# A change to a kernel

A Trainium2 kernel in Tile. Each change is traced through the code before it is run; then its result is given, and at the end why.

## The inputs

From the reference program:

~~~python
kernel_name = 'mk_gnn_ffn_d2_gnn_r8_2711c7'
~~~

The reference program's inputs, by name, type and shape:

~~~text
x: float32 [12500, 256]
src: int32 [212500]
dst: int32 [212500]
L0_gnn_W: float32 [256, 256]
L0_gnn_att_src: float32 [4, 64]
L0_gnn_att_dst: float32 [4, 64]
L0_gnn_bias: float32 [256]
L0_ffn_Wr: float32 [256, 8]
L0_ffn_br: float32 [8]
L0_ffn_W1: float32 [8, 256, 256]
L0_ffn_b1: float32 [8, 256]
L0_ffn_g1: float32 [8, 256]
L0_ffn_be1: float32 [8, 256]
L0_ffn_m1: float32 [8, 256]
L0_ffn_v1: float32 [8, 256]
L0_ffn_W2: float32 [8, 256, 256]
L0_ffn_b2: float32 [8, 256]
L0_ffn_g2: float32 [8, 256]
L0_ffn_be2: float32 [8, 256]
L0_ffn_m2: float32 [8, 256]
L0_ffn_v2: float32 [8, 256]
L0_ffn_Wo: float32 [8, 256, 256]
L0_ffn_bo: float32 [8, 256]
L1_gnn_W: float32 [256, 256]
L1_gnn_att_src: float32 [8, 32]
L1_gnn_att_dst: float32 [8, 32]
L1_gnn_bias: float32 [256]
L1_gnn_gamma: float32 [256]
L1_gnn_beta: float32 [256]
L1_ffn_W_gat: float32 [256, 16]
L1_ffn_att_src: float32 [4, 4]
L1_ffn_att_dst: float32 [4, 4]
L1_ffn_b_gat: float32 [16]
L1_ffn_ln_gamma: float32 [16]
L1_ffn_ln_beta: float32 [16]
L1_ffn_W1: float32 [4, 256, 512]
L1_ffn_b1: float32 [4, 512]
L1_ffn_W2: float32 [4, 512, 256]
L1_ffn_b2: float32 [4, 256]
L1_ffn_edge_index: int32 [2, 131072]
~~~

## The kernel

This version passes the check below. Parts that the changes do not touch are left out, as marked.

~~~python
from contextlib import ExitStack
import concourse.bass as bass
import concourse.tile as tile
from concourse import mybir
from concourse.bass import ds
F32 = mybir.dt.float32
F32R = mybir.dt.float32r
BF16 = mybir.dt.bfloat16
I32 = mybir.dt.int32
AF = mybir.ActivationFunctionType
ALU = mybir.AluOpType
AX = mybir.AxisListType
PSUM = bass.MemoryType.PSUM
DRAM = bass.MemoryType.DRAM
N = 12500
D = 256
P = 128
NT = 125
NTILE = N // NT
NPAIR = NTILE // 2
E0 = 212500
R0, C0 = 125, 1700
EG = 131072
RG, CG = 128, 1024
T0 = 18
TG = 17
NTG = 66
NTH = 104
FP = 64
BP = 2560
# ... lines 31 to 33 left out
def window(ap, dims):
    return bass.AP(ap.tensor, ap.offset, dims, runtime_checks=ap.runtime_checks)
class Graph:
    def __init__(self, H, W, T, E, blk, nblk):
        self.H, self.W, self.T, self.E = H, W, T, E
        self.C = W // H
        self.ROW = W + 2 * H
        self.blk, self.nblk = blk, nblk
        self.eps_den = None
# ... lines 43 to 45 left out
def _build(ctx, tc, nc, d, out, stop, force_slow):
    v, s, pe, gp, sy = nc.vector, nc.scalar, nc.tensor, nc.gpsimd, nc.sync
    s.preload_act_table_set("natural_log_exp_and_others")
    cp = ctx.enter_context(tc.tile_pool(name="const", bufs=1))
    dr = ctx.enter_context(tc.tile_pool(name="dram", bufs=1, space=DRAM))
    g0 = Graph(4, D, T0, E0, SB0, E0 // SB0)
    g1 = Graph(8, D, T0, E0, SB0, E0 // SB0)
    g2 = Graph(4, 16, TG, EG, SBG, EG // SBG)
    g0.tab = dr.tile([N, g0.ROW], F32, name="tab0")
    g1.tab = dr.tile([N, g1.ROW], F32, name="tab1")
    g2.tab = dr.tile([N, g2.ROW], F32, name="tab2")
    g0.srcp = g1.srcp = dr.tile([E0 + BP], I32, name="srcp0")
    g0.dlp = g1.dlp = dr.tile([FP + E0 + BP], BF16, name="dlp0")
    g2.srcp = dr.tile([EG + BP], I32, name="srcp2")
    g2.dlp = dr.tile([FP + EG + BP], BF16, name="dlp2")
# ... lines 61 to 63 left out
    g2.dsti = dst2
    x2d = dr.tile([N, D], F32, name="x2d")
    x3d = dr.tile([N, D], F32, name="x3d")
# ... lines 67 to 69 left out
    ident = cp.tile([P, P], F32, name="ident")
    anti = cp.tile([P, P], F32, name="anti")
    identb = cp.tile([P, P], BF16, name="identb")
# ... lines 73 to 75 left out
    gp.iota(iorow_i, pattern=[[1, P]], base=0, channel_multiplier=0)
    gp.iota(iocol_i, pattern=[[1, 1]], base=0, channel_multiplier=1)
# ... lines 78 to 101 left out
    def attw(pool, g, name, w, asrc, adst):
        H, W = g.H, g.W
        wc = pool.tile([P, 2, g.ROW], F32, name=f"wc{name}")
        sy.dma_start(wc[:, :, 0:W], w.rearrange("(k p) c -> p k c", p=P))
        with tc.tile_pool(name=f"attw{name}", bufs=1) as tp:
# ... lines 107 to 109 left out
            for k in range(2):
                for q in range(2):
                    pr = tp.tile([P, W], F32, name=f"pr{k}{q}")
# ... lines 113 to 117 left out
    def pads(g, pp):
        pi = pp.tile([P, BP // P], I32, name="pi")
        pb = pp.tile([P, FP], BF16, name="pb")
# ... lines 121 to 135 left out
    def row_starts(g, pp, pps, df, rows, cols, nt, name):
# ... lines 137 to 140 left out
        pr = pps.tile([P, 512], F32, name="mm")
# ... lines 142 to 156 left out
        pr2 = pps.tile([P, 512], F32, name="mm")
# ... lines 158 to 166 left out
        mx = pp.tile([1, 2], F32, name="mx")
# ... lines 168 to 175 left out
    with tc.tile_pool(name="pre0", bufs=1) as pp, tc.tile_pool(name="pre0p", bufs=1, space=PSUM) as pps:
# ... lines 177 to 203 left out
    g2.rpi = cp.tile([1, NTH], I32, name="rpi2")
    def sort_steps(pp, pps):
# ... lines 206 to 223 left out
        cur = [ka, kb]
# ... lines 225 to 236 left out
                pt = pps.tile([P, 512], F32, name="mm")
# ... lines 238 to 286 left out
    def rstd_of(sp, var, eps, name):
        sh = list(var.shape)
        vp = sp.tile(sh, F32, name=f"vp{name}")
        v.tensor_scalar(vp, var, eps, None, ALU.add)
        y = sp.tile(sh, F32, name=f"ry{name}")
        s.activation(y, vp, AF.Ln)
        s.activation(y, y, AF.Exp, scale=-0.5)
        t = sp.tile(sh, F32, name=f"rt{name}")
        if sh[1] == 1:
            v.scalar_tensor_tensor(t, y, vp, y, ALU.mult, ALU.mult)
        else:
            v.tensor_tensor(t, y, vp, ALU.mult)
            v.tensor_tensor(t, t, y, ALU.mult)
        v.tensor_scalar(t, t, -0.5, 1.5, ALU.mult, ALU.add)
        v.tensor_tensor(y, y, t, ALU.mult)
        return y
    def layernorm(sp, xt, name):
        n = xt.shape[0]
        st = sp.tile([n, 6], F32, name=f"bst{name}")
        v.bn_stats(st, xt)
        mv = sp.tile([n, 2], F32, name=f"bmv{name}")
        v.bn_aggr(mv, st)
        y = rstd_of(sp, mv[:, 1:2], 1e-5, name)
        xn = sp.tile([n, D], F32, name=f"xn{name}")
        v.tensor_scalar(xn, xt, mv[:, 0:1], y, ALU.subtract, ALU.mult)
        return xn
    def turned(pm, xn):
        pt = pm.tile([P, 2, NT], F32, name="mm")
        for k in range(2):
            pe.transpose(pt[:, k, :], xn[:, k * P : (k + 1) * P], ident[:NT, :NT])
        return pt
    def table(sp, pm, g, wc, xT, i):
        pt = pm.tile([P, 512], F32, name="mm")
        for k in range(2):
            pe.matmul(pt[:NT, : g.ROW], xT[:, k, :], wc[:, k, :], start=(k == 0), stop=(k == 1))
        row = sp.tile([NT, g.ROW], F32, name="row", bufs=1)
        s.copy(row, pt[:NT, : g.ROW])
        sy.dma_start(g.tab[ds(i * NT, NT), :], row)
    def load_own(sp, g, i, bufs=None, name="own"):
        own = sp.tile([NT, g.ROW], F32, name=name, bufs=bufs)
# ... lines 327 to 339 stand in the diff
            self.Q = [k.tile([P, 2, H, T], F32, name=f"Q{q}") for q in range(2)]
            self.z = [k.tile([P, 3 * H], F32, name=f"z{q}") for q in range(2)]
            self.fz = [k.tile([P, 3 * H], BF16, name=f"fz{q}") for q in range(2)]
            self.S = [k.tile([2 * H, P + 1], F32, name=f"S{q}") for q in range(2)]
            for q in range(2):
                v.memset(self.Q[q], NEG)
                v.memset(self.z[q], 0.0)
                v.memset(self.fz[q], 0.0)
                v.memset(self.S[q], NEG)
# ... lines 349 to 355 stand in the diff
            if self.next == len(self.chunks):
                return
            i, q = self.chunks[self.next]
            self.next += 1
            if q == 0:
                self.m[i] = self.pre(i)
            m, g = self.m[i], self.g
            H, T, W = g.H, g.T, g.W
            t0, n = self.cols[q]
            R = self.r.tile([P, self.ch, g.ROW], F32, name="R")
            for t in range(n):
                gp.indirect_dma_start(
                    out=R[:, t, :], out_offset=None, in_=g.tab[:, :],
                    in_offset=bass.IndirectOffsetOnAxis(ap=m["idx"][:, t0 + t : t0 + t + 1], axis=0))
            asc = m["asc"]
            s.copy(asc[:, 0, :, t0 : t0 + n], R[:, 0:n, W : W + H].rearrange("p t h -> p h t"))
# ... lines 372 to 377 stand in the diff
            par = i % 2
            m = dict(i=i, R=[])
            idx = w.tile([P, T + 1], I32, name="idx", bufs=3)
            v.tensor_copy(idx[0:1, T : T + 1], g.rpi[0:1, i : i + 1])
            st = sy.value_load(idx[0:1, T : T + 1], min_val=0, max_val=g.E)
            sy.dma_start(idx[:, 0:T], g.srcp[ds(st, P * T)].rearrange("(p t) -> p t", t=T))
            dlw = w.tile([P, T + 2], BF16, name="dlw")
# ... lines 385 to 391 stand in the diff
            v.tensor_copy(prs[:, 0, :], a)
            v.tensor_tensor(r1, a, prs[:, 0, :], ALU.subtract)
            v.tensor_copy(prs[:, 1, :], r1)
            v.tensor_tensor(prs[:, 2, :], r1, prs[:, 1, :], ALU.subtract)
            oht = drow.rearrange("p (e t) -> p e t", t=T)
            v.tensor_scalar(oht, oht, iocol[:NT, par : par + 1], None, ALU.is_equal)
            aos = w.tile([P, 2, H, T], F32, name="aos")
            if self.wide:
                ao = self.pm.tile([P, 512], F32, name="mm")
                ao = ao[:, : T * 6 * H].rearrange("p (t q a) -> p t q a", t=T, q=3)
                for t in range(T):
                    pe.matmul(ao[:, t], oht[:, :, t], prs, start=True, stop=True)
                av = [ao[:, :, q, :].rearrange("p t (a h) -> p a h t", a=2) for q in range(3)]
                s.copy(aos, av[0])
                for q in (1, 2):
                    for a2 in range(2):
                        v.tensor_tensor(aos[:, a2], aos[:, a2], av[q][:, a2], ALU.add)
            else:
                ao = self.pm.tile([P, 512], F32, name="mm")
                ao = ao[:, : T * 2 * H].rearrange("p (t a) -> p t a", t=T)
                for t in range(T):
                    for q in range(3):
                        pe.matmul(ao[:, t, :], oht[:, :, t], prs[:, q, :], start=(q == 0), stop=(q == 2))
                s.copy(aos, ao.rearrange("p t (a h) -> p a h t", a=2))
            nb = w.tile([P, T + 1], F32, name="nb")
            v.tensor_tensor(nb, dlw[:, 1 : T + 2], dlw[:, 0 : T + 1], ALU.not_equal)
            v.tensor_scalar(nb, nb, NEG, None, ALU.mult)
            nbm = w.tile([P, T], F32, name="nbm")
            v.tensor_scalar(nbm, nb[:, 0:T], -1.0, NEG, ALU.mult, ALU.add)
            Q, fz = self.Q[par], self.fz[par]
            v.tensor_copy(Q[:, 0, :, 1:T], nb[:, 1:T].unsqueeze(1).to_broadcast([P, H, T - 1]))
            v.tensor_copy(Q[:, 1, :, 1:T], nb[:, T - 1 : 0 : -1].unsqueeze(1).to_broadcast([P, H, T - 1]))
            fm = w.tile([P, 2, T], F32, name="fm")
            v.tensor_tensor_scan(fm[:, 0, :], nb[:, 0:T], zeros[:, :T], 0.0, ALU.add, ALU.min)
            v.tensor_tensor_scan(fm[:, 1, :], nb[:, T:0:-1], zeros[:, :T], 0.0, ALU.add, ALU.min)
            ib = w.tile([P, 1], F32, name="ib")
            v.tensor_reduce(ib, nb[:, 1:T], AX.X, ALU.min)
            v.tensor_tensor(
                fz.rearrange("p (a h) -> p a h", h=H)[:, 0:3:2, :],
                nb[:, 0 : T + 1 : T].unsqueeze(2).to_broadcast([P, 2, H]),
                ib.unsqueeze(2).to_broadcast([P, 2, H]), ALU.add)
            pc = self.pc.tile([P, 2 * P + 2 * H], F32, name="pc")
            pe.matmul(pc[: 2 * H, 0:P], fz[:, 0 : 2 * H], identb, start=True, stop=False)
            pe.matmul(pc[: 2 * H, 0:P], fz[:, H : 3 * H], antib, start=False, stop=True)
            fs = w.tile([2 * H, P], BF16, name="fs")
            s.copy(fs, pc[: 2 * H, 0:P])
            es = w.tile([P, H, T], F32, name="es")
            v.tensor_tensor(es, aos[:, 0], aos[:, 1], ALU.add)
# ... lines 440 to 446 stand in the diff
            H, T, W, ROW = g.H, g.T, g.W, g.ROW
            par = m["i"] % 2
            Q, z, S = self.Q[par], self.z[par], self.S[par]
            aos, fm, fs, pc, es, asc = (m[k] for k in ("aos", "fm", "fs", "pc", "es", "asc"))
            v.tensor_copy(asc[:, 1], asc[:, 0, :, ::-1])
            sc = w.tile([P, 2, H, T], F32, name="sc")
            v.tensor_tensor_scan(
                sc.rearrange("p a h t -> p (a h t)"), Q.rearrange("p a h t -> p (a h t)"),
                asc.rearrange("p a h t -> p (a h t)"), NEG, ALU.add, ALU.max)
            v.tensor_copy(z.rearrange("p (a h) -> p a h", h=H)[:, 0:3:2, :], sc[:, :, :, T - 1])
            pe.matmul(pc[: 2 * H, P : 2 * P], z[:, 0 : 2 * H], ident, start=True, stop=False)
            pe.matmul(pc[: 2 * H, P : 2 * P], z[:, H : 3 * H], anti, start=False, stop=True)
            v.tensor_tensor_scan(S[:, 1 : P + 1], fs, pc[: 2 * H, P : 2 * P], NEG, ALU.add, ALU.max)
            srv = w.tile([2 * H, P], F32, name="srv")
            s.copy(srv, S[:, P - 1 :: -1])
# ... lines 462 to 468 stand in the diff
            v.tensor_tensor(sc, sc, e2, ALU.max)
            seg = w.tile([P, H, T], F32, name="seg")
            v.tensor_tensor(seg, sc[:, 0], sc[:, 1, :, ::-1], ALU.max)
            v.tensor_tensor(seg, seg, aos[:, 0], ALU.max)
            v.tensor_tensor(seg, seg, aos[:, 1], ALU.add)
            v.scalar_tensor_tensor(seg, seg, 0.2, seg, ALU.mult, ALU.max)
            v.tensor_tensor(e2[:, 0], asc[:, 0], aos[:, 1], ALU.add)
# ... lines 476 to 499 stand in the diff
                for t in range(n):
                    pe.matmul(U[:NT], oh[:, t, :], R[:, t, :], start=(t0 + t == 0), stop=(t0 + t == T - 1))
                self.gather()
                yield
            return U[:NT], m["own"]
    class SlowPools:
        def __init__(self, c):
            self.w = c.enter_context(tc.tile_pool(name="sw", bufs=1))
            self.p = c.enter_context(tc.tile_pool(name="sp", bufs=1, space=PSUM))
            k = c.enter_context(tc.tile_pool(name="sk", bufs=1))
            self.base = k.tile([P, 1], F32, name="base")
    def slow_ranges(g, c, name):
        k = c.enter_context(tc.tile_pool(name="srk", bufs=1))
        rng = k.tile([1, 2 * NTH], I32, name=f"rng{name}")
        nb, blk = g.nblk, g.blk
        rows = R0 if g is not g2 else RG
        per = nb // rows
        with tc.tile_pool(name="sr", bufs=1) as pp, tc.tile_pool(name="srp", bufs=1, space=PSUM) as pps:
            di = pp.tile([rows, per, blk], I32, name="di")
# ... lines 519 to 521 left out
            for q, op in enumerate((ALU.max, ALU.min)):
                bm = pp.tile([rows, per], F32, name=f"bm{q}")
                v.tensor_reduce(bm, df, AX.X, op)
                sy.dma_start(bmm[q, 0:nb].rearrange("(p a) -> p a", a=per), bm)
            b1 = pp.tile([NTH, nb], F32, name="b1")
            b2 = pp.tile([NTH, nb], F32, name="b2")
# ... lines 528 to 544 left out
            for q in range(2):
                pr = pps.tile([1, NTH], F32, name="pr")
# ... lines 547 to 549 left out
    def agg_slow(sl, g, i, rng, own):
        H, W, ROW, C, B = g.H, g.W, g.ROW, g.C, g.blk
# ... lines 552 to 556 left out
        acc = w.tile([NT, ROW], F32, name="acc")
        v.memset(acc, 0.0)
        def block(e):
# ... lines 560 to 563 left out
            R = w.tile([B, ROW], F32, name="sR")
# ... lines 565 to 570 left out
            oh = w.tile([B, NT], F32, name="soh")
            v.tensor_scalar(oh, iorow[:B, :NT], rel, None, ALU.is_equal)
            return R, oh
        with tc.For_i(lo, hi, 1) as e:
            R, oh = block(e)
            ohm = w.tile([B, NT], F32, name="ohm")
            v.tensor_scalar(ohm, oh, -NEG, NEG, ALU.mult, ALU.add)
            for h in range(H):
                X = w.tile([B, NT], F32, name="X")
# ... lines 580 to 582 left out
                mx = w.tile([NT, 1], F32, name="smx")
# ... lines 584 to 591 left out
        es = w.tile([NT, H], F32, name="es")
# ... lines 593 to 595 left out
        s.activation(acc[:, W + H : ROW], es, AF.Exp)
        with tc.For_i(lo, hi, 1) as e:
            R, oh = block(e)
            pt = sl.p.tile([NT, B], F32, name="px")
            pe.transpose(pt, oh, ident[:B, :B])
            ohT = w.tile([NT, B], F32, name="ohT")
            v.tensor_copy(ohT, pt)
            pa = sl.p.tile([B, 2 * H], F32, name="pa")
            pe.matmul(pa, ohT, adm, start=True, stop=True)
            ee = w.tile([B, H], F32, name="ee")
            v.tensor_tensor(ee, R[:, W : W + H], pa[:, 0:H], ALU.add)
            v.scalar_tensor_tensor(ee, ee, 0.2, ee, ALU.mult, ALU.max)
            v.tensor_tensor(ee, ee, pa[:, H : 2 * H], ALU.subtract)
            v.tensor_scalar(ee, ee, 0.0, None, ALU.min)
            s.activation(R[:, W : W + H], ee, AF.Exp)
            Rh = R[:, 0:W].rearrange("p (h c) -> p h c", h=H)
            v.tensor_tensor(Rh, Rh, R[:, W : W + H].unsqueeze(2).to_broadcast([B, H, C]), ALU.mult)
            pu = sl.p.tile([NT, W + H], F32, name="spu")
            pe.matmul(pu, oh, R[:, 0 : W + H], start=True, stop=True)
            v.tensor_tensor(acc[:, 0 : W + H], acc[:, 0 : W + H], pu, ALU.add)
        return acc
    def normalised(sp, g, U, own, y=None):
        H, W, ROW, C = g.H, g.W, g.ROW, g.C
        dw = sp.tile([NT, 2 * H], F32, name="dw")
        s.copy(dw, U[:, W:ROW])
        ws = sp.tile([NT, H], F32, name="ws")
# ... lines 622 to 629 stand in the diff
        yv = y.rearrange("p (h c) -> p h c", h=H)
        v.tensor_tensor(yv, own[:, 0:W].rearrange("p (h c) -> p h c", h=H), ws.unsqueeze(2).to_broadcast([NT, H, C]), ALU.mult)
        v.tensor_tensor(y, y, U[:, 0:W], ALU.add)
        v.tensor_tensor(yv, yv, tot.unsqueeze(2).to_broadcast([NT, H, C]), ALU.mult)
        return y
    def split(eng, hi, lo, x):
        s.copy(hi, x)
        eng.tensor_tensor(lo, x, hi, ALU.subtract)
    def mm3(ps, wh, wl, xh, xl, first, last):
        pe.matmul(ps, wh, xh, start=first, stop=False)
        pe.matmul(ps, wh, xl, start=False, stop=False)
        pe.matmul(ps, wl, xh, start=False, stop=last)
    E8 = 8
    wA = ctx.enter_context(ExitStack())
    wp = wA.enter_context(tc.tile_pool(name="wp", bufs=1))
    WF = []
    for n in ("W1", "W2", "Wo"):
        WF.append((wp.tile([P, E8, 2, D], F32R, name=f"{n}h"), wp.tile([P, E8, 2, D], F32R, name=f"{n}l")))
    Wrh = wp.tile([P, 2, E8], F32R, name="Wrh")
    Wrl = wp.tile([P, 2, E8], F32R, name="Wrl")
    bo = wp.tile([E8, D], F32, name="bo")
    sy.dma_start(bo, d["L0_ffn_bo"])
    bias0 = bcast(wp, "bias0", d["L0_gnn_bias"], D)
# ... lines 653 to 655 left out
    with ExitStack() as c0:
        k0 = c0.enter_context(tc.tile_pool(name="k0", bufs=1))
        sp = c0.enter_context(tc.tile_pool(name="p0", bufs=2))
        pm = c0.enter_context(tc.tile_pool(name="p0p", bufs=2, space=PSUM))
        pw = c0.enter_context(tc.tile_pool(name="p0w", bufs=1, space=PSUM))
        wc0 = attw(k0, g0, "0", d["L0_gnn_W"], d["L0_gnn_att_src"], d["L0_gnn_att_dst"])
        def ffn0_weights():
            wr = k0.tile([P, 2, E8], F32, name="wr")
            sy.dma_start(wr, d["L0_ffn_Wr"].rearrange("(k p) e -> p k e", p=P))
            split(v, Wrh, Wrl, wr)
            for l in "12":
# ... lines 667 to 679 left out
                sb = wp.tile([P, 16], F32, name=f"shift{l}")
# ... lines 681 to 683 left out
            for l, n in enumerate(("W1", "W2", "Wo")):
                wf = k0.tile([P, E8, 2, D], F32, name="wf")
                sy.dma_start(wf, d[f"L0_ffn_{n}"].rearrange("e (k p) c -> p e k c", p=P))
                if l < 2:
                    sb = k0.tile([P, E8, D], F32, name="sbb")
# ... lines 689 to 695 left out
        GR = 4
        work = ffn0_weights()
        for q in range(NTILE // GR):
            x4 = sp.tile([NT, GR, D], F32, name="x4")
            sy.dma_start(x4, d["x"][ds(q * GR * NT, GR * NT), :].rearrange("(a p) c -> p a c", p=NT))
            st = sp.tile([NT, GR, 6], F32, name="st4")
            mv = sp.tile([NT, GR, 2], F32, name="mv4")
# ... lines 703 to 717 left out
                    pt = pm.tile([P, 512], F32, name="pr")
# ... lines 719 to 726 left out
        for _ in work:
            pass
    def softmax8(sp, lg):
        mx = sp.tile([NT, 1], F32, name="gmx")
        v.tensor_reduce(mx, lg, AX.X, ALU.max)
        v.tensor_scalar(mx, mx, -1.0, None, ALU.mult)
        ex = sp.tile([NT, E8], F32, name="gex", bufs=4)
        sm = sp.tile([NT, 1], F32, name="gsm")
        s.activation(ex, lg, AF.Exp, bias=mx, accum_out=sm)
# ... lines 736 to 738 left out
    def phase1_edges(sp, pm, pr, agg):
        xh = sp.tile([P, 2, 2 * NT], F32R, name="xh")
        xl = sp.tile([P, 2, 2 * NT], F32R, name="xl")
        x1, gw = [], []
        for k in range(2):
            i = pr * 2 + k
            kk = slice(k * NT, (k + 1) * NT)
            xt = sp.tile([NT, D], F32, name="xt")
            sy.dma_start(xt, d["x"][ds(i * NT, NT), :])
            U, own = yield from agg(i)
# ... lines 749 to 756 left out
            pg = pm.tile([P, 512], F32, name="mm")
# ... lines 758 to 763 left out
            pw = pm.tile([P, 512], F32, name="mm")
            pe.transpose(pw[:E8, :NT], w, ident[:NT, :NT])
            wT = sp.tile([E8, NT], F32, name="wT")
            s.copy(wT, pw[:E8, :NT])
            pb = pm.tile([P, 512], F32, name="mm")
# ... lines 769 to 772 left out
    def phase1_experts(sp, pm, xh, xl, x1, gw):
        def hidden(e, l, hh, hl):
            wh, wl = WF[l]
            ps = pm.tile([P, 2, 2 * NT], F32, name="mm")
            hf = sp.tile([P, 2, 2 * NT], F32, name="hf")
            for j in range(2):
                jj = slice(j * P, (j + 1) * P)
                for c in range(2):
                    mm3(ps[:, j], wh[:, e, c, jj], wl[:, e, c, jj], hh[:, c, :], hl[:, c, :], c == 0, c == 1)
                s.activation(hf[:, j], ps[:, j], AF.Relu, bias=shifts[l][:, 2 * e + j : 2 * e + j + 1])
            nh = sp.tile([P, 2, 2 * NT], F32R, name="hh", bufs=4)
            nl = sp.tile([P, 2, 2 * NT], F32R, name="hl", bufs=4)
            split(v, nh, nl, hf)
            return nh, nl
        def outer(e, hh, hl):
            wh, wl = WF[2]
            for k in range(2):
                kk = slice(k * NT, (k + 1) * NT)
                po = pm.tile([P, 512], F32, name="mm")
                for c in range(2):
                    mm3(po[:NT, :D], hh[:, c, kk], hl[:, c, kk], wh[:, e, c, :], wl[:, e, c, :], c == 0, c == 1)
                v.scalar_tensor_tensor(x1[k], po[:NT, :D], gw[k][:, e : e + 1], x1[k], ALU.mult, ALU.add)
        h1, h2 = {}, {}
        for e in range(E8 + 2):
            if e < E8:
                h1[e] = hidden(e, 0, xh, xl)
            if 1 <= e <= E8:
                h2[e - 1] = hidden(e - 1, 1, *h1.pop(e - 1))
            if e >= 2:
                outer(e - 2, *h2.pop(e - 2))
            yield
    def phase1_rows(sp, pm, pr, x1):
        for k in range(2):
            i = pr * 2 + k
            sy.dma_start(x2d[ds(i * NT, NT), :], x1[k])
            xn = layernorm(sp, x1[k], "a")
            xTk = sp.tile([P, 2, NT], F32, name="xTk", bufs=1)
            s.copy(xTk, turned(pm, xn))
            yield
            table(sp, pm, g1, wc1, xTk, i)
            yield
    def done(gen):
        while True:
            try:
                next(gen)
            except StopIteration as e:
# ... lines 819 to 827 stand in the diff
            u = agg_slow(sl, g, i, rng, own)
            v.tensor_scalar(sl.base, sl.base, float(NT), None, ALU.add)
            return u, own
            yield
        return f
    fl0 = nc.values_load(flag0[0:1, 0:1], min_val=0, max_val=1)
    with tc.If(fl0 > 0) as cmp:
        with ExitStack() as c:
            sp = c.enter_context(tc.tile_pool(name="s1", bufs=2))
            pm = c.enter_context(tc.tile_pool(name="pm1", bufs=2, space=PSUM))
            pf = c.enter_context(tc.tile_pool(name="pf1", bufs=3, space=PSUM))
            ed = Edges(c, pm, g0, NTILE, 3, 10, True, 1)
            state = {}
            none = iter(())
            for pr in range(NPAIR + 2):
                ed_ = phase1_edges(sp, pm, pr, ed.sums) if pr < NPAIR else none
                ex = phase1_experts(sp, pf, *state[pr - 1]) if 1 <= pr <= NPAIR else none
                ro = phase1_rows(sp, pm, pr - 2, state.pop(pr - 2)[2]) if pr >= 2 else none
                state[pr] = woven((ed_, 18, 0.0, 0.9), (ex, 10, 0.0, 1.0), (ro, 4, 0.0, 0.4))[0]
    with cmp.Else():
        with ExitStack() as c:
            rng = slow_ranges(g0, c, "0")
            sl = SlowPools(c)
            sp = c.enter_context(tc.tile_pool(name="s1", bufs=2))
            pm = c.enter_context(tc.tile_pool(name="pm1", bufs=3, space=PSUM))
            v.memset(sl.base, 0.0)
            with tc.For_i(0, NPAIR, 1) as pr:
                st = done(phase1_edges(sp, pm, pr, stepped(sl, g0, rng)))
# ... lines 856 to 858 left out
    def dump(xd):
        with tc.tile_pool(name="dbg", bufs=2) as sp:
# ... lines 861 to 866 left out
    E4 = 4
    w1 = ctx.enter_context(tc.tile_pool(name="w1", bufs=1))
    V1 = [w1.tile([P, E4, 2, 512], F32R, name=f"V1{q}") for q in "hl"]
    V2 = [w1.tile([P, E4, 4, D], F32R, name=f"V2{q}") for q in "hl"]
    b2 = w1.tile([E4, D], F32, name="b2")
    b1 = w1.tile([P, 16], F32, name="b1")
    lt = w1.tile([NT, E4, E4], F32, name="lt")
    bgat = bcast(w1, "bgat", d["L1_ffn_b_gat"], 16)
    lng = bcast(w1, "lng", d["L1_ffn_ln_gamma"], 16)
    lnb = bcast(w1, "lnb", d["L1_ffn_ln_beta"], 16)
# ... lines 877 to 880 left out
        pt = pps.tile([P, 512], F32, name="mm")
# ... lines 882 to 900 left out
    def phase2_tile(sp, pm, k, i, half, pair, agg):
        xt = sp.tile([NT, D], F32, name="xt")
        sy.dma_start(xt, x2d[ds(i * NT, NT), :])
        U, own = done(agg(i))
        y = normalised(sp, g1, U, own)
        v.tensor_tensor(y, y, k["bias"], ALU.add)
# ... lines 907 to 919 left out
    with tc.If(fl0 > 0) as cmp:
        with ExitStack() as c:
# ... lines 922 to 924 left out
            pm = c.enter_context(tc.tile_pool(name="pm2", bufs=4, space=PSUM))
            ed = Edges(c, pm, g1, NTILE, 3, 14, False)
            sorting = sort_steps(pp, pm)
            weights = ffn1_weights(pp, pm)
            for i in range(NTILE):
                phase2_tile(sp, pm, kk, i, i % 2, i // 2, ed.sums)
                for _ in range(2):
                    next(sorting, None)
                if i % 6 == 3:
                    next(weights, None)
            for _ in sorting:
                pass
            for _ in weights:
                pass
    with cmp.Else():
        with ExitStack() as c:
            with tc.tile_pool(name="t2", bufs=1) as pp, tc.tile_pool(name="pm2", bufs=3, space=PSUM) as pm:
                for _ in sort_steps(pp, pm):
                    pass
                for _ in ffn1_weights(pp, pm):
                    pass
            rng = slow_ranges(g1, c, "1")
            sl = SlowPools(c)
            kk = phase2_constants(c.enter_context(tc.tile_pool(name="k2", bufs=1)))
            sp = c.enter_context(tc.tile_pool(name="s2", bufs=2))
            pm = c.enter_context(tc.tile_pool(name="pm2", bufs=3, space=PSUM))
            v.memset(sl.base, 0.0)
            with tc.For_i(0, NPAIR, 1) as pr:
                for h in range(2):
                    phase2_tile(sp, pm, kk, pr * 2 + h, h, pr, stepped(sl, g1, rng))
# ... lines 955 to 1031 stand in the diff
                    for c in range(2):
                        mm3(ps[:, j2], V1[0][:, e, c, jj], V1[1][:, e, c, jj], xh[:, c, :], xl[:, c, :], c == 0, c == 1)
# ... lines 1034 to 1067 stand in the diff
            sl = SlowPools(c)
            sp = c.enter_context(tc.tile_pool(name="s3", bufs=2))
# ... lines 1070 to 1076 stand in the diff
    "L0_ffn_g2", "L0_ffn_be2", "L0_ffn_m2", "L0_ffn_v2", "L0_ffn_Wo", "L0_ffn_bo", "L1_gnn_W", "L1_gnn_att_src",
    "L1_gnn_att_dst", "L1_gnn_bias", "L1_gnn_gamma", "L1_gnn_beta", "L1_ffn_W_gat", "L1_ffn_att_src",
    "L1_ffn_att_dst", "L1_ffn_b_gat", "L1_ffn_ln_gamma", "L1_ffn_ln_beta", "L1_ffn_W1", "L1_ffn_b1", "L1_ffn_W2",
    "L1_ffn_b2", "L1_ffn_edge_index",
]
def kernel(**inputs):
    import numpy as np
    import concourse.bacc as bacc
    from concourse.bass_utils import run_bass_kernel_spmd
    nc = bacc.Bacc("TRN2", target_bir_lowering=False, num_devices=1)
    arrays, d = {}, {}
    for name in _INS:
        a = np.ascontiguousarray(inputs[name])
        arrays[f"in_{name}"] = a
        d[name] = nc.dram_tensor(f"in_{name}", a.shape, mybir.dt.from_np(a.dtype), kind="ExternalInput").ap()
    out = nc.dram_tensor("out", (N, D), F32, kind="ExternalOutput").ap()
# ... lines 1093 to 1096 left out
~~~

## The check

Each version is built for the chip and then run in the instruction-level simulator with its race detector on. The run must end, and the outputs must be finite and agree with the reference within bounds. A version can fail by a data race, a semaphore race, a deadlock, NaN or inf, wrong values, a read of memory that it has not written, or a refusal by the build. The simulator fills memory that was never written with NaN and refuses most reads of bytes that still belong to an earlier tile. Tile gives a tile its slot at its first write; tiles of one tag take their slots in the order in which the code first writes them, while other ready work may be reordered; a deadlock over slots is found when the kernel is built.

## Change 1, to the kernel above

~~~diff
--- before.py
+++ after.py
@@ -327,13 +327,13 @@
         sy.dma_start(own, g.tab[ds(i * NT, NT), :])
         return own
     class Edges:
-        def __init__(self, c, pm, g, nt, ch, ring, wide, pu=2):
+        def __init__(self, c, pm, g, nt, ch, ring, wide, pu=2, group=0, tail=0):
             self.g, self.nt, self.ch, self.wide = g, nt, ch, wide
             self.w = c.enter_context(tc.tile_pool(name="fw", bufs=2))
             self.r = c.enter_context(tc.tile_pool(name="fr", bufs=ring))
-            self.pm = pm
+            self.pm, self.group, self.tail = pm, group, tail
             self.pc = c.enter_context(tc.tile_pool(name="fpc", bufs=1, space=PSUM))
-            self.pu = c.enter_context(tc.tile_pool(name="fpu", bufs=pu, space=PSUM))
+            self.pu = c.enter_context(tc.tile_pool(name="fpu", bufs=pu, space=PSUM)) if pu else None
             self.ph = c.enter_context(tc.tile_pool(name="fph", bufs=1, space=PSUM))
             k = c.enter_context(tc.tile_pool(name="fk", bufs=1))
             H, T = g.H, g.T
@@ -349,7 +349,7 @@
             self.cols = [(t, min(ch, T - t)) for t in range(0, T, ch)]
             self.chunks = [(i, q) for i in range(nt) for q in range(len(self.cols))]
             self.next = 0
-            self.m = {}
+            self.m, self.X, self.og_of = {}, {}, {}
             for _ in range(ring):
                 self.gather()
         def gather(self):
@@ -372,6 +372,17 @@
             m["R"].append(R)
             if t0 + n == T:
                 self.chain(m)
+        def own(self, i):
+            if not self.group:
+                return load_own(self.w, self.g, i, 3)
+            q, j = divmod(i, self.group)
+            if j == 0:
+                n = min(self.group, self.nt - i)
+                self.og = self.og_of[q] = self.w.tile([NT, self.group, self.g.ROW], F32, name="own", bufs=5)
+                sy.dma_start(
+                    self.og[:, 0:n],
+                    self.g.tab[ds(i * NT, n * NT), :].rearrange("(a p) c -> p a c", p=NT))
+            return self.og[:, j]
         def pre(self, i):
             g, w = self.g, self.w
             H, T, W, ROW = g.H, g.T, g.W, g.ROW
@@ -385,7 +396,7 @@
             sy.dma_start(dlw, window(g.dlp[ds(st + (FP - 1), P * T + 2)], [[T, P], [1, T + 2]]))
             drow = w.tile([NT, P * T], BF16, name="drow")
             sy.dma_start(drow, g.dlp[ds(st + FP, P * T)].partition_broadcast(NT))
-            own = load_own(w, g, i, 3)
+            own = m["own"] = self.own(i)
             a = own[:, W:ROW]
             prs = w.tile([NT, 3, 2 * H], BF16, name="prs")
             r1 = w.tile([NT, 2 * H], F32, name="r1")
@@ -440,7 +451,7 @@
             v.scalar_tensor_tensor(es, es, 0.2, es, ALU.mult, ALU.max)
             v.tensor_tensor(es, es, nbm.unsqueeze(1).to_broadcast([P, H, T]), ALU.add)
             asc = w.tile([P, 2, H, T], F32, name="asc")
-            m.update(idx=idx, own=own, oht=oht, aos=aos, fm=fm, fs=fs, pc=pc, es=es, asc=asc)
+            m.update(idx=idx, oht=oht, aos=aos, fm=fm, fs=fs, pc=pc, es=es, asc=asc)
             return m
         def chain(self, m):
             g, w = self.g, self.w
@@ -462,7 +473,13 @@
             pc2 = pc[:, 2 * P :]
             pe.matmul(pc2[:, 0:H], S[:, 0:P], ident[: 2 * H, 0:H], start=True, stop=True)
             pe.matmul(pc2[:, H : 2 * H], srv, ident[: 2 * H, H : 2 * H], start=True, stop=True)
-            e2 = w.tile([P, 2, H, T], F32, name="e2")
+            if self.group:
+                q, j = divmod(m["i"], self.group)
+                if j == 0:
+                    self.X[q] = self.window(q)
+                e2 = self.X[q][1][:, j]
+            else:
+                e2 = w.tile([P, 2, H, T], F32, name="e2")
             v.tensor_tensor(
                 e2, fm.unsqueeze(2).to_broadcast([P, 2, H, T]),
                 pc2.rearrange("p (a h) -> p a h", a=2).unsqueeze(3).to_broadcast([P, 2, H, T]), ALU.add)
@@ -476,24 +493,40 @@
             v.scalar_tensor_tensor(e2[:, 0], e2[:, 0], 0.2, e2[:, 0], ALU.mult, ALU.max)
             v.tensor_tensor(e2[:, 0], e2[:, 0], seg, ALU.subtract)
             v.tensor_tensor(e2[:, 1], es, seg, ALU.subtract)
+            if self.group:
+                return
             e2v = e2.rearrange("p a h t -> p (a h) t")
             for (t0, n), R in zip(self.cols, m["R"]):
                 s.activation(R[:, 0:n, W:ROW].rearrange("p t a -> p a t"), e2v[:, :, t0 : t0 + n], AF.Exp)
-        def sums(self, i):
-            if i >= self.nt:
-                return None, load_own(self.w, self.g, i, 2, "own_alone")
+        def window(self, q):
+            H, T = self.g.H, self.g.T
+            n = self.group * 2 * H * T
+            x = self.w.tile([P, n + self.tail], F32, name="X", bufs=5)
+            gp.memset(x[:, n:], 0.0)
+            if (q + 1) * self.group > self.nt:
+                v.memset(x[:, 0:n], 0.0)
+            return x, x[:, 0:n].rearrange("p (j a h t) -> p j a h t", j=self.group, a=2, h=H), x[:NT, n:]
+        def sums(self, i, U=None):
             g, w, m = self.g, self.w, self.m.pop(i)
-            H, T, W, C = g.H, g.T, g.W, g.C
+            H, T, W, ROW, C = g.H, g.T, g.W, g.ROW, g.C
             ohs = []
             for t0, n in self.cols:
-                po = self.ph.tile([P, 8, P], BF16, name="po")
-                for t in range(n):
-                    pe.transpose(po[:, t, :NT], m["oht"][:, :, t0 + t], identb[:NT, :NT])
                 oh = w.tile([P, self.ch, NT], F32, name="oh", bufs=4)
-                s.copy(oh[:, 0:n, :], po[:, 0:n, :NT])
+                for b in range(0, n, 8):
+                    nb = min(8, n - b)
+                    po = self.ph.tile([P, 8, P], BF16, name="po")
+                    for t in range(nb):
+                        pe.transpose(po[:, t, :NT], m["oht"][:, :, t0 + b + t], identb[:NT, :NT])
+                    s.copy(oh[:, b : b + nb, :], po[:, 0:nb, :NT])
                 ohs.append(oh)
+            if self.group:
+                q, j = divmod(i, self.group)
+                X = self.X[q][1][:, j].rearrange("p a h t -> p t (a h)")
+                for (t0, n), R in zip(self.cols, m["R"]):
+                    gp.tensor_copy(R[:, 0:n, W:ROW], X[:, t0 : t0 + n])
             yield
-            U = self.pu.tile([P, g.ROW], F32, name="U")
+            if U is None:
+                U = self.pu.tile([P, g.ROW], F32, name="U")
             for (t0, n), R, oh in zip(self.cols, m["R"], ohs):
                 Rh = R[:, 0:n, 0:W].rearrange("p t (h c) -> p t h c", h=H)
                 v.tensor_tensor(Rh, Rh, R[:, 0:n, W : W + H].unsqueeze(3).to_broadcast([P, n, H, C]), ALU.mult)
@@ -622,8 +655,6 @@
         v.scalar_tensor_tensor(ws, dw[:, 0:H], 0.0, dw[:, H : 2 * H], ALU.is_equal, ALU.add)
         tot = sp.tile([NT, H], F32, name="tot")
         v.tensor_tensor(tot, dw[:, 0:H], ws, ALU.add)
-        if g.eps_den:
-            v.tensor_scalar(tot, tot, g.eps_den, None, ALU.add)
         v.reciprocal(tot, tot)
         if y is None:
             y = sp.tile([NT, W], F32, name=f"y{W}", bufs=1)
@@ -819,9 +850,20 @@
                 return e.value
     def woven(*gens):
         todo = sorted((lo + (hi - lo) * (q + 1) / n, j) for j, (g, n, lo, hi) in enumerate(gens) for q in range(n))
+        ends = [None] * len(gens)
+        def step(j):
+            try:
+                next(gens[j][0])
+                return True
+            except StopIteration as e:
+                ends[j] = ends[j] or e.value
+                return False
         for _, j in todo:
-            next(gens[j][0], None)
-        return [done(g[0]) for g in gens]
+            step(j)
+        for j in range(len(gens)):
+            while step(j):
+                pass
+        return ends
     def stepped(sl, g, rng):
         def f(i):
             own = load_own(sl.w, g, i)
@@ -955,77 +997,96 @@
     if stop == "p2":
         return dump(x3d)
     g2.eps_den = 1e-16
-    def gates(sp, g, U, own):
-        if U is None:
-            y = sp.tile([NT, 16], F32, name="y16", bufs=1)
-            v.tensor_scalar(y, own[:, 0:16], 1.0 / (1.0 + g.eps_den), None, ALU.mult)
-        else:
-            y = normalised(sp, g, U, own)
-        v.tensor_tensor(y, y, bgat, ALU.add)
-        st = sp.tile([NT, 6], F32, name="gst")
-        v.bn_stats(st, y)
-        mv = sp.tile([NT, 2], F32, name="gmv")
-        v.bn_aggr(mv, st)
-        r = rstd_of(sp, mv[:, 1:2], 1e-5, "g")
-        v.tensor_scalar(y, y, mv[:, 0:1], r, ALU.subtract, ALU.mult)
-        v.tensor_tensor(y, y, lng, ALU.mult)
-        v.tensor_tensor(y, y, lnb, ALU.add)
-        sco = sp.tile([NT, E4], F32, name="sco")
-        v.tensor_reduce(sco, y.rearrange("p (h e) -> p e h", h=4), AX.X, ALU.add)
+    def rsqrt(sp, x, name):
+        sh = list(x.shape)
+        b = sp.tile(sh, I32, name=f"qb{name}")
+        v.tensor_scalar(b, x.bitcast(I32), 1, None, ALU.logical_shift_right)
+        f = sp.tile(sh, F32, name=f"qf{name}")
+        v.tensor_scalar(f, b, -1.0, float(0x5F3759DF), ALU.mult, ALU.add)
+        v.tensor_copy(b, f)
+        y = b.bitcast(F32)
+        for q in range(4):
+            t = sp.tile(sh, F32, name=f"qt{name}")
+            v.tensor_tensor(t, y, x, ALU.mult)
+            v.tensor_tensor(t, t, y, ALU.mult)
+            v.tensor_scalar(t, t, -0.5, 1.5, ALU.mult, ALU.add)
+            z = sp.tile(sh, F32, name=f"qy{name}", bufs=2)
+            v.tensor_tensor(z, y, t, ALU.mult)
+            y = z
+        return y
+    def wide(t, n, m=16):
+        return t.unsqueeze(1).to_broadcast([NT, n, m])
+    def gate_scores(sp, y, n, name):
+        v.tensor_tensor(y, y, wide(bgat, n), ALU.add)
+        mu = sp.tile([NT, n], F32, name=f"mu{name}")
+        v.tensor_reduce(mu, y, AX.X, ALU.add)
+        v.tensor_scalar(mu, mu, 1.0 / 16, None, ALU.mult)
+        v.tensor_tensor(y, y, mu.unsqueeze(2).to_broadcast([NT, n, 16]), ALU.subtract)
+        sq = sp.tile([NT, n, 16], F32, name=f"sq{name}")
+        v.tensor_tensor(sq, y, y, ALU.mult)
+        var = sp.tile([NT, n], F32, name=f"var{name}")
+        v.tensor_reduce(var, sq, AX.X, ALU.add)
+        v.tensor_scalar(var, var, 1.0 / 16, 1e-5, ALU.mult, ALU.add)
+        r = rsqrt(sp, var, name)
+        v.tensor_tensor(y, y, r.unsqueeze(2).to_broadcast([NT, n, 16]), ALU.mult)
+        v.tensor_tensor(y, y, wide(lng, n), ALU.mult)
+        v.tensor_tensor(y, y, wide(lnb, n), ALU.add)
+        sco = sp.tile([NT, n, E4], F32, name=f"sco{name}")
+        v.tensor_reduce(sco, y.rearrange("p n (h e) -> p n e h", h=4), AX.X, ALU.add)
         v.tensor_scalar(sco, sco, 0.25, None, ALU.mult)
-        sa = sco.unsqueeze(2).to_broadcast([NT, E4, E4])
-        sb = sco.unsqueeze(1).to_broadcast([NT, E4, E4])
-        gt = sp.tile([NT, E4, E4], F32, name="gt")
-        eq = sp.tile([NT, E4, E4], F32, name="eq")
+        mx = sp.tile([NT, n], F32, name=f"gmx{name}")
+        v.tensor_reduce(mx, sco, AX.X, ALU.max)
+        return sco, mx.unsqueeze(2).to_broadcast([NT, n, E4])
+    def gate_weights(sp, sco, ex, w, name):
+        n = sco.shape[1]
+        gt = sp.tile([NT, n, E4, E4], F32, name=f"gt{name}")
+        eq = sp.tile([NT, n, E4, E4], F32, name=f"eq{name}")
+        sa = sco.unsqueeze(3).to_broadcast([NT, n, E4, E4])
+        sb = sco.unsqueeze(2).to_broadcast([NT, n, E4, E4])
         v.tensor_tensor(gt, sb, sa, ALU.is_gt)
         v.tensor_tensor(eq, sb, sa, ALU.is_equal)
-        v.tensor_tensor(eq, eq, lt, ALU.mult)
+        v.tensor_tensor(eq, eq, lt.unsqueeze(1).to_broadcast([NT, n, E4, E4]), ALU.mult)
         v.tensor_tensor(gt, gt, eq, ALU.add)
-        rk = sp.tile([NT, E4], F32, name="rk")
+        rk = sp.tile([NT, n, E4], F32, name=f"rk{name}")
         v.tensor_reduce(rk, gt, AX.X, ALU.add)
-        mx = sp.tile([NT, 1], F32, name="gmx")
-        v.tensor_reduce(mx, sco, AX.X, ALU.max)
-        v.tensor_scalar(mx, mx, -1.0, None, ALU.mult)
-        ex = sp.tile([NT, E4], F32, name="gex4")
-        s.activation(ex, sco, AF.Exp, bias=mx)
-        v.scalar_tensor_tensor(ex, rk, 1.5, ex, ALU.is_lt, ALU.mult)
-        sm = sp.tile([NT, 1], F32, name="gsm")
-        v.tensor_reduce(sm, ex, AX.X, ALU.add)
+        v.scalar_tensor_tensor(w, rk, 1.5, ex, ALU.is_lt, ALU.mult)
+        sm = sp.tile([NT, n], F32, name=f"gsm{name}")
+        v.tensor_reduce(sm, w, AX.X, ALU.add)
         v.reciprocal(sm, sm)
-        v.tensor_scalar(ex, ex, sm, None, ALU.mult)
-        return ex
-    def phase3_gates(sp, pm, pr, agg):
-        acc, gw = [], []
-        for k in range(2):
-            i = pr * 2 + k
-            xt = sp.tile([NT, D], F32, name="xt", bufs=6)
-            sy.dma_start(xt, x3d[ds(i * NT, NT), :])
-            U, own = done(agg(i))
-            w = gates(sp, g2, U, own)
-            wk = sp.tile([NT, E4], F32, name="wk", bufs=6)
-            v.tensor_copy(wk, w)
-            gw.append(wk)
-            pw = pm.tile([P, 512], F32, name="mm")
-            pe.transpose(pw[:E4, :NT], w, ident[:NT, :NT])
-            wT = sp.tile([E4, NT], F32, name="wT")
-            s.copy(wT, pw[:E4, :NT])
-            pb = pm.tile([P, 512], F32, name="mm")
-            pe.matmul(pb[:NT, :D], wT, b2, start=True, stop=True)
-            v.tensor_tensor(xt, xt, pb[:NT, :D], ALU.add)
-            acc.append(xt)
-        return acc, gw
-    def phase3_nodes(sp, pm, pr, acc, gw):
+        v.tensor_tensor(w, w, sm.unsqueeze(2).to_broadcast([NT, n, E4]), ALU.mult)
+    def attended(sp, g, U, own, n, name):
+        H, W, ROW, C = g.H, g.W, g.ROW, g.C
+        dw = sp.tile([NT, n, 2 * H], F32, name=f"dw{name}")
+        s.copy(dw, U[:, :, W:ROW])
+        ws = sp.tile([NT, n, H], F32, name=f"ws{name}")
+        v.scalar_tensor_tensor(ws, dw[:, :, 0:H], 0.0, dw[:, :, H : 2 * H], ALU.is_equal, ALU.add)
+        tot = sp.tile([NT, n, H], F32, name=f"tot{name}")
+        v.tensor_tensor(tot, dw[:, :, 0:H], ws, ALU.add)
+        v.tensor_scalar(tot, tot, g.eps_den, None, ALU.add)
+        v.reciprocal(tot, tot)
+        y = sp.tile([NT, n, W], F32, name=f"y{name}")
+        yv = y.rearrange("p n (h c) -> p n h c", h=H)
+        v.tensor_tensor(
+            yv, own[:, :, 0:W].rearrange("p n (h c) -> p n h c", h=H),
+            ws.unsqueeze(3).to_broadcast([NT, n, H, C]), ALU.mult)
+        v.tensor_tensor(y, y, U[:, :, 0:W], ALU.add)
+        v.tensor_tensor(yv, yv, tot.unsqueeze(3).to_broadcast([NT, n, H, C]), ALU.mult)
+        return y
+    def phase3_experts(sp, pf, pr, gw):
         xT = sp.tile([P, 2, 2 * NT], F32, name="xTp")
         sy.dma_start(xT, xt3d[ds(pr, 1)].rearrange("o p (c f) -> (o p) c f", c=2))
+        acc = sp.tile([NT, 2, D], F32, name="acc")
+        sy.dma_start(acc, x3d[ds(pr * 2 * NT, 2 * NT), :].rearrange("(a p) c -> p a c", p=NT))
         xh = sp.tile([P, 2, 2 * NT], F32R, name="xh")
         xl = sp.tile([P, 2, 2 * NT], F32R, name="xl")
         split(v, xh, xl, xT)
-        for e in range(E4):
+        yield
+        def hidden(e):
             hf = sp.tile([P, 4, 2 * NT], F32, name="hf")
             hh = sp.tile([P, 4, 2 * NT], F32R, name="hh")
             hl = sp.tile([P, 4, 2 * NT], F32R, name="hl")
             for jp in range(2):
-                ps = pm.tile([P, 2, 2 * NT], F32, name="mm")
+                ps = pf.tile([P, 2, 2 * NT], F32, name="mm")
                 for j2 in range(2):
                     j = jp * 2 + j2
                     jj = slice(j * P, (j + 1) * P)
@@ -1034,34 +1095,91 @@
                     s.activation(hf[:, j], ps[:, j2], AF.Gelu, bias=b1[:, 4 * e + j : 4 * e + j + 1])
                 jq = slice(2 * jp, 2 * jp + 2)
                 split(v, hh[:, jq], hl[:, jq], hf[:, jq])
+            return hh, hl
+        def outer(e, hh, hl):
             for k in range(2):
                 kk = slice(k * NT, (k + 1) * NT)
-                po = pm.tile([P, 512], F32, name="mm")
+                po = pf.tile([P, 512], F32, name="mm")
                 for c in range(4):
                     mm3(po[:NT, :D], hh[:, c, kk], hl[:, c, kk], V2[0][:, e, c, :], V2[1][:, e, c, :], c == 0, c == 3)
-                v.scalar_tensor_tensor(acc[k], po[:NT, :D], gw[k][:, e : e + 1], acc[k], ALU.mult, ALU.add)
+                v.scalar_tensor_tensor(acc[:, k], po[:NT, :D], gw[:, k, e : e + 1], acc[:, k], ALU.mult, ALU.add)
+        h = {}
+        for e in range(E4 + 1):
+            if e < E4:
+                h[e] = hidden(e)
+                yield
+            if e > 0:
+                outer(e - 1, *h.pop(e - 1))
+                yield
         for k in range(2):
-            sy.dma_start(out[ds((pr * 2 + k) * NT, NT), :], acc[k])
+            pw = pf.tile([P, 512], F32, name="mm")
+            pe.transpose(pw[:E4, :NT], gw[:, k], ident[:NT, :NT])
+            wT = sp.tile([E4, NT], F32, name="wT")
+            s.copy(wT, pw[:E4, :NT])
+            pb = pf.tile([P, 512], F32, name="mm")
+            pe.matmul(pb[:NT, :D], wT, b2, start=True, stop=True)
+            v.tensor_tensor(acc[:, k], acc[:, k], pb[:NT, :D], ALU.add)
+        sy.dma_start(out[ds(pr * 2 * NT, 2 * NT), :].rearrange("(a p) c -> p a c", p=NT), acc)
+    GQ = 4
+    def phase3_edges(sp, ed, pu, q):
+        n = min(GQ, NTG - q * GQ)
+        U = pu.tile([P, GQ, g2.ROW], F32, name="U")
+        for j in range(n):
+            yield from ed.sums(q * GQ + j, U[:, j])
+        y = attended(sp, g2, U[:NT, 0:n], ed.og_of.pop(q)[:, 0:n], n, f"e{n}")
+        return gate_scores(sp, y, n, f"e{n}")
     flb = cp.tile([1, 1], I32, name="flagb")
     v.tensor_tensor(flb, flag0, flag2, ALU.mult)
     fl2 = nc.values_load(flb[0:1, 0:1], min_val=0, max_val=1)
     with tc.If(fl2 > 0) as cmp:
         with ExitStack() as c:
             sp = c.enter_context(tc.tile_pool(name="s3", bufs=2))
-            pm = c.enter_context(tc.tile_pool(name="pm3", bufs=4, space=PSUM))
-            ed = Edges(c, pm, g2, NTG, 6, 9, True)
-            order, rest = [], list(range(NTG // 2, NPAIR))
-            for pr in range(NTG // 2):
-                order.append(pr)
-                if pr % 2 == 1 and rest:
-                    order.append(rest.pop(0))
-            order += rest
-            prev = None
-            for pr in order + [None]:
-                cur = (pr, *phase3_gates(sp, pm, pr, ed.sums)) if pr is not None else None
-                if prev is not None:
-                    phase3_nodes(sp, pm, *prev)
-                prev = cur
+            pf = c.enter_context(tc.tile_pool(name="pf3", bufs=4, space=PSUM))
+            pm = c.enter_context(tc.tile_pool(name="pm3", bufs=1, space=PSUM))
+            pu = c.enter_context(tc.tile_pool(name="pu3", bufs=1, space=PSUM))
+            nr = NTILE - NTG
+            wr = c.enter_context(tc.tile_pool(name="k3", bufs=1)).tile([NT, nr, E4], F32, name="wr")
+            with tc.tile_pool(name="r3", bufs=1) as rp:
+                o = rp.tile([NT, nr, g2.ROW], F32, name="own_rest")
+                sy.dma_start(o, g2.tab[ds(NTG * NT, nr * NT), :].rearrange("(a p) c -> p a c", p=NT))
+                y = rp.tile([NT, nr, 16], F32, name="y_rest")
+                v.tensor_scalar(y, o[:, :, 0:16], 1.0 / (1.0 + g2.eps_den), None, ALU.mult)
+                sco, mx = gate_scores(rp, y, nr, "r")
+                ex = rp.tile([NT, nr, E4], F32, name="ex_rest")
+                v.tensor_tensor(ex, sco, mx, ALU.subtract)
+                s.activation(ex, ex, AF.Exp)
+                gate_weights(rp, sco, ex, wr, "r")
+            ed = Edges(c, pm, g2, NTG, TG, 10, True, 0, GQ, GQ * E4)
+            rest = [(pr, wr[:, 2 * pr - NTG : 2 * pr - NTG + 2]) for pr in range(NTG // 2, NPAIR)]
+            nq = -(-NTG // GQ)
+            for pr, w in rest[:3]:
+                done(phase3_experts(sp, pf, pr, w))
+            rest = rest[3:]
+            scores = None
+            for q in range(nq + 1):
+                x, _, tail = ed.X[q] if q < nq else ed.window(q)
+                pairs = []
+                if scores is not None:
+                    sco, mx = scores
+                    n = sco.shape[1]
+                    tv = tail[:, 0 : n * E4].rearrange("p (n e) -> p n e", e=E4)
+                    v.tensor_tensor(tv, sco, mx, ALU.subtract)
+                s.activation(x, x, AF.Exp)
+                if scores is not None:
+                    w = sp.tile([NT, GQ, E4], F32, name="wk", bufs=3)
+                    gate_weights(sp, sco, tv, w[:, 0:n], f"e{n}")
+                    pairs = [((q - 1) * GQ // 2 + k, w[:, 2 * k : 2 * k + 2]) for k in range(n // 2)]
+                for _ in range(2 if q == 0 else 1 if q < 6 or q > 10 else 0):
+                    if rest:
+                        pairs.append(rest.pop(0))
+                gens = [(phase3_experts(sp, pf, pr, w), 10, k / len(pairs), (k + 1) / len(pairs)) for k, (pr, w) in enumerate(pairs)]
+                scores = None
+                if q < nq:
+                    scores = woven((phase3_edges(sp, ed, pu, q), 4 * GQ // 2 + 1, 0.0, 1.0), *gens)[0]
+                else:
+                    pairs = [done(g[0]) for g in gens]
+            for pr, w in rest:
+                done(phase3_experts(sp, pf, pr, w))
     with cmp.Else():
         with ExitStack() as c:
             rng = slow_ranges(g2, c, "2")
@@ -1070,7 +1188,16 @@
             pm = c.enter_context(tc.tile_pool(name="pm3", bufs=3, space=PSUM))
             v.memset(sl.base, 0.0)
             with tc.For_i(0, NPAIR, 1) as pr:
-                phase3_nodes(sp, pm, pr, *phase3_gates(sp, pm, pr, stepped(sl, g2, rng)))
+                gw = sp.tile([NT, 2, E4], F32, name="gw")
+                for k in range(2):
+                    u, own = done(stepped(sl, g2, rng)(pr * 2 + k))
+                    y = attended(sp, g2, u.unsqueeze(1), own.unsqueeze(1), 1, "s")
+                    sco, mx = gate_scores(sp, y, 1, "s")
+                    ex = sp.tile([NT, 1, E4], F32, name="exs")
+                    v.tensor_tensor(ex, sco, mx, ALU.subtract)
+                    s.activation(ex, ex, AF.Exp)
+                    gate_weights(sp, sco, ex, gw[:, k : k + 1], "s")
+                done(phase3_experts(sp, pm, pr, gw))
 _INS = [
     "x", "src", "dst", "L0_gnn_W", "L0_gnn_att_src", "L0_gnn_att_dst", "L0_gnn_bias", "L0_ffn_Wr", "L0_ffn_br",
     "L0_ffn_W1", "L0_ffn_b1", "L0_ffn_g1", "L0_ffn_be1", "L0_ffn_m1", "L0_ffn_v1", "L0_ffn_W2", "L0_ffn_b2",
~~~

### Trace

1. Hunks.
- `Edges.__init__`: `group`, `tail`; no `fpu` pool when `pu` is 0.
- Dicts `X`, `og_of`.
- `own`: tag "own" [125,4,24], 5 slots, one DMA per group; `pre` uses it.
- `chain`: `e2` becomes slice j of a window, and the Exp leaves.
- `window`: tag "X", 560 columns, 5 slots.
- `sums`: transposes in batches of 8, GpSimd copy X→R, `U` passed in.
- `normalised`: `eps_den` goes.
- `woven`: keeps return values.
- New `rsqrt`, `gate_scores`, `gate_weights`, `attended`, `phase3_experts`, `phase3_edges`.
- Fast phase 3: pf3 4, pm3 1, pu3 1; ch 17, ring 10.
- Slow phase 3 calls the new functions.

2. Phases 1 and 2. With `group=0` and n=3 the batch loop runs once. `eps_den` is None for g0 and g1. `ends[j] or e.value` keeps the returned sequence, since later stops give None.

3. PSUM banks. pf3 4, pm3 1 (`ao` 17·24=408 ≤ 512), pu3 1 (384 B), fpc 1 (1056 B), fph 1 (2048 B). The total is 8 of 8.

4. SBUF per partition. w1 about 66,900. s3: xTp, xh, xl 12,000, acc 4,096, hf/hh/hl 24,000, small tiles about 6,600, together 46,700. fw: oh 4×8,512=34,048, X 11,200, drow 8,704, own 1,920, the rest about 7,300, together 63,200. fr 10×1,632=16,320. fk and k3 about 2,900. The sum is about 196,000 against about 208 KiB. That leaves about 17,000 for `const`, whose lines are mostly left out; its printed tiles take about 1,700. Could `wp` (98,304 for its six weight tiles alone) still be open? The old phase 3 already held about 150,000, and the two would not have fitted together. `r3` closes before `Edges` opens.

5. Is a window whole at its Exp? `cols` is [(0,17)], so each `gather` does `pre` and `chain` of one tile. The constructor covers tiles 0–9, and `sums(i)` adds tile i+10. At the top of trip q, tiles up to 4q+9 are traced, and X[q] needs 4q+3. The first `tensor_tensor` into `e2` writes all 128×136 elements, and `gp.memset(x[:, n:], 0.0)` writes the tail. For q=16, 68 > 66 triggers `v.memset(x[:, 0:n], 0.0)` before tiles 64 and 65 write. For q=17, `ed.window(q)` sets both parts. `s.activation(x, x, AF.Exp)` reads written bytes only, once per window.

6. Slots of X and own. In trip q, tile 4q+12 opens group q+3, so q to q+3 are live: 4 of 5. `tv` is the tail of X[q] and is read in trip q. `pre` runs in tile order, so `self.og` is the right group. The last group loads `[:, 0:2]`, and `attended` reads `[:, 0:n]` with n=2.

7. `drow` has 2 slots, yet ten tiles are traced before `sums(0)` reads `oht`. Is there a cycle? drow(i) needs the transposes of `sums(i-2)`. Those pass through the single `po` slot into oh(i-2), and oh has 4 slots.
- X[0] needs drow(3), hence oh(0) and oh(1), which are free slots.
- X[1] needs drow(7), hence oh(5), hence the matmuls of tile 1, which need only X[0].
- X[q] needs oh(4q+1), hence the matmuls of tile 4q−3, in group q−1.
- X[16] needs drow(65), hence oh(63), hence tile 59, in group 14.

Every link points to an earlier group. A tag shared between the run-ahead code and later code could still block. However, `pm` now serves only `ao`, and the experts use `pf`. `pc`, `aos`, `es` and `asc` are freed in `chain` of the same tile. R(i+10) waits for the matmuls of tile i. The scheduler must hoist the transposes over earlier-traced work, which falls under the reordering of ready work.

8. Four accumulation groups share the bank of `U`. The Trainium skill, "PSUM — Partial Sum Buffer", says a first matmul clears the written-bits of the whole bank but not the data, so two open groups would corrupt each other. The code issues 17 matmuls for `U[:, 0]`, then 17 for `U[:, 1]`, and so on. Tile keeps TensorE instructions on one bank in queue order, and the same page says matmuls complete in program order. Finished sums stay readable. `attended` reads `U[:NT, 0:n]` on ScalarE and VectorE, which Tile serializes per bank. `y + U` has a single PSUM input. U(q+1) takes the one slot after those reads.

9. `gp.tensor_copy(R[:, 0:n, W:ROW], X[:, t0:t0+n])` is SBUF to SBUF, which GpSimd may do. In `p t (a h)`, a steps 68 and h steps 17; 4·17=68, so the merge holds. The order matches the old `e2v`. The earlier `s.copy(asc…)` reads the same tile R, and Tile orders the overwrite after it.

10. `oh` batches are b=0, 8, 16 with nb=8, 8, 1. All 17 columns are written before the matmuls read them.

11. `rsqrt`. The Trainium skill, "DVE: scalar operands, raw-bit mode, write accounting and state across instructions", says logical shifts are exact on raw bits and the immediate is a raw pattern; the code passes the integer 1. For var=1.0: 0x3F800000>>1=532,676,608, and 1,597,463,007 minus that is 1,064,786,399, below 2^31, read as about 0.966. The fp32 rounding moves only low mantissa bits. Four Newton steps reach fp32 accuracy, and var ≥ 1e-5. In `r3` "qt" has one slot, freed once `z` is written. "qy" has 2: z2 reuses z0 after z1 has read it.

12. Operand shapes. The 4-D `tensor_tensor` calls have three free dims, within the three-dimensional patterns of that instruction. The new `scalar_tensor_tensor` calls have two free dims. All inputs start at partition 0. `sco` and `gmx` have 2 slots and are consumed in the next trip.

13. Coverage of `out`. Trip q≥1 gives pairs 2(q−1)+k: q=1 gives 0 and 1, q=16 gives 30 and 31, q=17 (n=2) gives 32. `rest` holds 33–49: 3 first, then 2+5+7=14, so all 17. Pair 33 reads `wr[:, 0:2]` and pair 49 reads `wr[:, 32:34]`.

14. Experts. There are 9 yields, and the tenth step finishes a pair before the next starts. `hh` and `hl` have 2 slots: hidden(e+1) is traced after outer(e−1) frees one. The `b2` term moves to the end, which changes only rounding. In the slow branch both halves of `gw` are written before `phase3_experts` reads it.

15. Weighing. No fault is certain. The remaining risks, in order: SBUF space with `const` partly unseen, the hoisting needed in step 7, and the encoding of the shift immediate. The riskiest new access is the Exp over the whole window, closed by the 4q+9 lookahead and the two memsets in `window`. The version is expected to pass.

Verdict before the run: it passes the check (chance of passing: 64 in 100).

### Result

The version passed the check.

## Why change 1 passed

A near version deadlocked:

~~~text
DeadlockException: Deadlock detected!
Tile acc_95994 (needed by I-95995, InstDMACopy from kernel.py::1079) is waiting for a slot of tag 'acc' (without tag= or offset=, a tile's tag is its name) of pool 's3' (bufs=2); all of that tag's slots are held by acc_94889, acc_95371.
Tile xh_97054 (needed by I-97056, InstTensorCopy from kernel.py::667) is waiting for a slot of tag 'xh' (without tag= or offset=, a tile's tag is its name) of pool 's3' (bufs=2); all of that tag's slots are held by xh_95996, xh_96572.
[cut]
~~~

From that version to this one:

~~~diff
--- before.py
+++ after.py
@@ -1173,8 +1173,8 @@
                     if rest:
                         pairs.append(rest.pop(0))
-                gens = [(phase3_experts(sp, pf, pr, w), 9, k / len(pairs), (k + 1) / len(pairs)) for k, (pr, w) in enumerate(pairs)]
+                gens = [(phase3_experts(sp, pf, pr, w), 10, k / len(pairs), (k + 1) / len(pairs)) for k, (pr, w) in enumerate(pairs)]
                 scores = None
                 if q < nq:
-                    scores = woven((phase3_edges(sp, ed, pu, q), 9, 0.0, 1.0), *gens)[0]
+                    scores = woven((phase3_edges(sp, ed, pu, q), 4 * GQ // 2 + 1, 0.0, 1.0), *gens)[0]
                 else:
                     pairs = [done(g[0]) for g in gens]
~~~

The tightest place is tag "acc": pool s3 gives it 2 slots, and trips q=1–5 and q=11–16 weave three expert pairs. `phase3_experts` has 9 yields (1 + 4 `hidden` + 4 `outer`). The `b2` term and the store of `acc` to `out`, which frees the slot, come only in a tenth step. The count `10` in `gens` traces that step before the next pair's first step, so a third `acc` waits only on earlier code.

With `9`, all three endings fall to the closing `while step(j)` of `woven`. The message shows the third tile, acc_95994, waiting for slots held by acc_94889 and acc_95371. The message is cut, so the rest of the cycle is likely this: those two need their `pw` and `pb` tiles of tag "mm". By the check's rule, tiles of one tag are first written in code order, so these come after the third pair's 8 `po` tiles. Those share 4 slots of pf3 and are freed only by updates of the third `acc`, which has no slot. The `xh` line follows from this: xh_95996 likely belongs to the stalled pair.

The other changed line is inert, since `4 * GQ // 2 + 1` is 9.

On a chip. No chip run of this version is shown, and a pass in the simulator leaves that open.

The trace in hindsight. Step 14 decided it: 9 yields, and "the tenth step finishes a pair before the next starts". It did not tie this to the 2 slots of `acc` against three pairs per trip, and step 15 left that place out of its ranking. The pass settles the doubts of step 15 for the build and the simulator: SBUF space suffices, the hoisting of step 7 happens, and the shift in `rsqrt` gives values within bounds. Step 4 rested on left-out lines of `const` and on an inference that `wp` is closed. Step 7 rested on the scheduler's reordering.

To carry over. When generators are interleaved by a step count, count their yields and check that the step after the last yield, which frees a tile, is traced before more tiles of that tag are opened than the pool has slots. Check also whether that deferred step needs a tag whose earlier tiles wait on the blocked one.
